# A change to a kernel

A Trainium2 kernel in Tile for eight cores. Each change is traced through the code before it is run; then its result is given, and at the end why.

## The inputs

From the reference program:

~~~python
kernel_name = 'mk_seq_preln_d1_jaxref_r4_45ac32'
~~~

The reference program's inputs, by name, type and shape, before any split over the cores:

~~~text
L0_attn_x: bfloat16 [2, 2048, 256]
L0_attn_W_B: bfloat16 [16, 256]
L0_attn_W_C: bfloat16 [16, 256]
L0_attn_W_dt1: bfloat16 [64, 256]
L0_attn_W_dt2: bfloat16 [256, 64]
L0_attn_b_dt2: bfloat16 [256]
L0_attn_log_A: bfloat16 [256, 16]
L0_attn_D_skip: bfloat16 [256]
L0_ffn_Wr: bfloat16 [256, 8]
L0_ffn_br: bfloat16 [8]
L0_ffn_W1: bfloat16 [8, 256, 1024]
L0_ffn_b1: bfloat16 [8, 1024]
L0_ffn_W2: bfloat16 [8, 1024, 256]
L0_ffn_b2: bfloat16 [8, 256]
~~~

## The kernel

This version passes the check below.

~~~python
from contextlib import ExitStack
import concourse.bass as bass
import concourse.tile as tile
from concourse import mybir
from concourse.kernels.custom_comms.mesh import tile_mesh_allgather_device
A = mybir.ActivationFunctionType
OP = mybir.AluOpType
AX = mybir.AxisListType
F32 = mybir.dt.float32
F16 = mybir.dt.float16
BF = mybir.dt.bfloat16
PSUM = bass.MemoryType.PSUM
GROUP = [list(range(8))]
A2A = "R P S F -> S P R F"
T, D, N, R, E, H = 2048, 256, 16, 64, 8, 1024
NB = 4
TB = T // NB
KB = TB // 128
CAP = 128
QUARTER = ("core_b", "hbm")
def input_shard_spec():
    return {
        "L0_attn_x": ("core_a", None, None),
        "L0_attn_W_dt2": (QUARTER, None),
        "L0_attn_b_dt2": (QUARTER,),
        "L0_attn_log_A": (QUARTER, None),
        "L0_attn_D_skip": (QUARTER,),
    }
def bc(ap, axis, n):
    v = ap.unsqueeze(axis)
    return v.broadcast_to([n if i == axis else d for i, d in enumerate(v.shape)])
def kernel(tc, ins, outs):
    nc = tc.nc
    out = outs[0]
    x = ins["L0_attn_x"]
    V, S, G, PE = nc.vector, nc.scalar, nc.gpsimd, nc.tensor
    with (
        tc.tile_pool(name="const", bufs=1) as cp,
        tc.tile_pool(name="wts", bufs=1) as wp,
        tc.tile_pool(name="keep", bufs=1) as kp,
    ):
        xt = [kp.tile([128, KB, D], BF, name=f"xt{j}") for j in range(NB)]
        xo = [kp.tile([128, KB, 64], BF, name=f"xo{j}") for j in range(NB)]
        wst = cp.tile([96, D], BF, name="wst")
        wd2 = cp.tile([64, R], BF, name="wd2")
        la = cp.tile([128, N], BF, name="la")
        lat = cp.tile([8, 128], BF, name="lat")
        wd2T = cp.tile([65, 128], BF, name="wd2T")
        dsk = cp.tile([64, 1], BF, name="dsk")
        logA = ins["L0_attn_log_A"]
        S.preload_act_table_set("natural_log_exp_and_others")
        xsrc = x[0, :, :].rearrange("(j k p) d -> j p k d", j=NB, p=128)
        nc.sync.dma_start(out=xt[0][:, 0:2], in_=xsrc[0][:, 0:2])
        nc.sync.dma_start(out=xt[0][:, 2:4], in_=xsrc[0][:, 2:4])
        nc.scalar.dma_start(out=wst[0:16, :], in_=ins["L0_attn_W_B"][:, :])
        nc.scalar.dma_start(out=wst[16:32, :], in_=ins["L0_attn_W_C"][:, :])
        nc.scalar.dma_start(out=wst[32:96, :], in_=ins["L0_attn_W_dt1"][:, :])
        nc.scalar.dma_start(out=wd2[:], in_=ins["L0_attn_W_dt2"][:, :])
        nc.scalar.dma_start(out=la[0:64, :], in_=logA[:, :])
        nc.scalar.dma_start(out=la[64:128, :], in_=logA[:, :])
        pid = nc.sync.partition_id()
        dq = pid % 4
        def load_xo(j):
            src = x[0, j * TB:(j + 1) * TB, bass.ds(dq * 64, 64)].rearrange("(k p) d -> p k d", p=128)
            nc.sync.dma_start(out=xo[j][:], in_=src)
        load_xo(0)
        nc.sync.dma_start(out=wd2T[64:65, 0:64], in_=ins["L0_attn_b_dt2"][None, :])
        nc.sync.dma_start(out=wd2T[64:65, 64:128], in_=ins["L0_attn_b_dt2"][None, :])
        nc.sync.dma_start(out=lat[:], in_=logA[:, :].flatten().rearrange("(i p) -> i p", p=128))
        nc.sync.dma_start(out=dsk[:], in_=ins["L0_attn_D_skip"][:].unsqueeze(1))
        nc.sync.dma_start(out=xt[1][:], in_=xsrc[1])
        load_xo(1)
        ones = cp.tile([128, 128], F32, name="ones")
        idf = cp.tile([128, 128], F32, name="idf")
        G.memset(ones[:], 1.0)
        G.affine_select(out=idf[:], in_=ones[:], compare_op=OP.is_equal, fill=0.0, base=0,
                        pattern=[[-1, 128]], channel_multiplier=1)
        idb = cp.tile([128, 128], BF, name="idb")
        idh = cp.tile([128, 128], F16, name="idh")
        nidh = cp.tile([128, 128], F16, name="nidh")
        G.tensor_copy(idh[:], idf[:])
        G.tensor_copy(idb[:], idf[:])
        eps = cp.tile([128, 1], F32, name="eps")
        V.memset(eps[:], 1e-5)
        wbr = cp.tile([128, 2, 128], BF, name="wbr")
        wcr = cp.tile([128, 2, 128], BF, name="wcr")
        wd1T = cp.tile([128, 2, R], BF, name="wd1T")
        selA = cp.tile([128, 64, N], F16, name="selA")
        ysel = cp.tile([128, 8, 128], F16, name="ysel")
        ninv = cp.tile([128, 128], F16, name="ninv")
        d1 = [kp.tile([65, TB], BF, name=f"d1{j}") for j in range(2)]
        for j in range(2):
            V.memset(d1[j][64:65, :], 1.0)
        V.memset(ysel[:], 0.0)
        V.memset(ninv[:], 0.0)
        w_all = [kp.tile([128, 2 + T], F16, name=f"w_all{i}") for i in range(8)]
        for i in range(8):
            G.memset(w_all[i][:, 0:2], 0.0)
        xd = [kp.tile([128, TB], F16, name=f"xd{j}") for j in range(2)]
        x1 = kp.tile([128, NB, D], F32, name="x1")
        xn2 = kp.tile([128, NB, D], F16, name="xn2")
        oh = kp.tile([128, NB, E], F16, name="oh")
        wr = cp.tile([128, 2, E], BF, name="wr")
        wrf = cp.tile([128, 2, E], F32, name="wrf")
        brb = cp.tile([128, E], BF, name="brb")
        iota8 = cp.tile([128, E], F32, name="iota8")
        G.iota(iota8[:], pattern=[[1, E]], base=0, channel_multiplier=0, allow_small_or_imprecise_dtypes=True)
        w1 = wp.tile([128, E, 2, H], BF, name="w1")
        w2 = wp.tile([128, E, 8, D], BF, name="w2")
        b1p = wp.tile([128, H], BF, name="b1p")
        b2p = wp.tile([128, D], BF, name="b2p")
        G.memset(b1p[:], 0.0)
        G.memset(b2p[:], 0.0)
        def load_expert(e):
            nc.sync.dma_start(out=w1[:, e], in_=ins["L0_ffn_W1"][e].rearrange("(k p) h -> p k h", p=128))
            nc.sync.dma_start(out=w2[:, e], in_=ins["L0_ffn_W2"][e].rearrange("(k p) d -> p k d", p=128))
        with (
            tc.tile_pool(name="wk", bufs=2) as wk,
            tc.tile_pool(name="hot", bufs=4) as hot,
            tc.tile_pool(name="ptp", bufs=1, space=PSUM) as ptp,
            tc.tile_pool(name="pdw", bufs=2, space=PSUM) as pdw,
            ExitStack() as sched,
        ):
            sched.enter_context(tc.manual_schedule())
            def wprep1():
                p = ptp.tile([128, 2, 96], BF, name="pw", tag="tp")
                for k in range(2):
                    PE.transpose(p[:, k, :], wst[:, k * 128:(k + 1) * 128], idb[0:96, 0:96])
                S.copy(wd1T[:], p[:, :, 32:96])
                for k in range(2):
                    S.copy(wbr[:, k].rearrange("p (r n) -> p r n", n=N), bc(p[:, k, 0:16], 1, 8))
                for k in range(2):
                    S.copy(wcr[:, k].rearrange("p (r n) -> p r n", n=N), bc(p[:, k, 16:32], 1, 8))
                p = ptp.tile([64, 64], BF, name="pw2", tag="pj", bufs=2)
                PE.transpose(p[:], wd2[:], idb[0:64, 0:64])
                S.copy(wd2T[0:64, 0:128].rearrange("p (a r) -> p a r", a=2), bc(p[:], 1, 2))
            Aq = cp.tile([128, N], F32, name="Aq")
            nA = cp.tile([128, N], F32, name="nA")
            inv = cp.tile([64, N], F32, name="inv")
            Ap = cp.tile([128, 8], F32, name="Ap")
            d8 = cp.tile([128, 8], F32, name="d8")
            def wprep2():
                S.activation(Aq[:], la[:], A.Exp)
                V.tensor_scalar(nA[:], Aq[:], -1.0, None, OP.mult)
                for h in range(2):
                    o = slice(64 * h, 64 * h + 64)
                    V.tensor_tensor(selA[o], bc(idf[o, o], 2, N), bc(nA[o], 1, 64), OP.mult)
            def wprep3():
                G.tensor_scalar(nidh[:], idf[:], -1.0, None, OP.mult)
                p = ptp.tile([128, 8], BF, name="pw4", tag="py")
                PE.transpose(p[:], lat[:], idb[0:8, 0:8])
                S.activation(Ap[:], p[:], A.Exp)
                V.tensor_scalar(Ap[:], Ap[:], -1.0, 1e-8, OP.mult, OP.add)
                V.reciprocal(Ap[:], Ap[:])
                V.tensor_reduce(d8[:], idf[:].rearrange("p (a n) -> p a n", n=N), AX.X, OP.add)
                for i in range(8):
                    G.tensor_scalar(ysel[:, i, 8 * i:8 * i + 8], d8[:], Ap[:, i:i + 1], None, OP.mult)
                V.tensor_scalar(inv[:], Aq[0:64], -1.0, 1e-8, OP.mult, OP.add)
                V.reciprocal(inv[:], inv[:])
                V.tensor_scalar(inv[:], inv[:], -1.0, None, OP.mult)
                p = ptp.tile([16, 64], F32, name="pw3", tag="py")
                PE.transpose(p[:], inv[:], idf[0:64, 0:64])
                S.copy(ninv[0:16, 0:64], p[:])
            blk = [dict() for _ in range(NB)]
            def p0(j, ks):
                B = blk[j]
                if ks[0] == 0:
                    B["st"] = wk.tile([128, KB, 6], F32, name="st")
                    B["mv"] = wk.tile([128, KB, 2], F32, name="mv")
                for k in ks:
                    V.bn_stats(B["st"][:, k], xt[j][:, k])
                for k in ks:
                    V.bn_aggr(B["mv"][:, k], B["st"][:, k])
            def p1(j):
                B = blk[j]
                B["rs"] = rs = wk.tile([128, KB], F32, name="rs")
                B["nm"] = nm = wk.tile([128, KB], F32, name="nm")
                S.activation(rs[:], B["mv"][:, :, 1], A.Ln, bias=eps[:])
                S.activation(rs[:], rs[:], A.Exp, scale=-0.5)
                V.scalar_tensor_tensor(nm[:], B["mv"][:, :, 0], -1.0, rs[:], OP.mult, OP.mult)
            def p2(j):
                B = blk[j]
                B["xn"] = wk.tile([128, KB, D], F16, name="xn")
                B["xon"] = wk.tile([128, KB, 64], F16, name="xon")
                rs, nm = B["rs"], B["nm"]
                for k in range(KB):
                    S.activation(B["xon"][:, k], xo[j][:, k], A.Identity, bias=nm[:, k:k + 1], scale=rs[:, k:k + 1])
                for k in range(KB):
                    if j == 0:
                        V.tensor_scalar(B["xn"][:, k], xt[j][:, k], rs[:, k:k + 1], nm[:, k:k + 1], OP.mult, OP.add)
                    else:
                        S.activation(B["xn"][:, k], xt[j][:, k], A.Identity, bias=nm[:, k:k + 1], scale=rs[:, k:k + 1])
            def p3(j):
                B = blk[j]
                po = ptp.tile([64, TB], F16, name="po", tag="pj", bufs=2)
                for k in range(KB):
                    PE.transpose(po[:, k * 128:(k + 1) * 128], B["xon"][:, k], idh[:])
                B["xoT"] = wk.tile([64, TB], F16, name="xoT")
                S.copy(B["xoT"][:], po[:])
                B["xrep"] = wk.tile([128, 8, TB], F16, name="xrep")
                for i in range(8):
                    nc.sync.dma_start(out=B["xrep"][:, i], in_=bc(B["xoT"][8 * i:8 * i + 8, :], 1, 16))
                pt = ptp.tile([128, 2, TB], F16, name="pt", tag="tp")
                for h in range(2):
                    for k in range(KB):
                        PE.transpose(pt[:, h, k * 128:(k + 1) * 128], B["xn"][:, k, h * 128:(h + 1) * 128], idh[:])
                B["xnT"] = wk.tile([128, 2, TB], F16, name="xnT")
                for h in range(2):
                    (V.tensor_copy if j == 0 and h else S.copy)(B["xnT"][:, h], pt[:, h])
            def loads(j):
                if j + 2 < NB:
                    nc.sync.dma_start(out=xt[j + 2][:], in_=xsrc[j + 2])
                    load_xo(j + 2)
                if j == 0:
                    nc.sync.dma_start(out=wr[:], in_=ins["L0_ffn_Wr"][:, :].rearrange("(k p) e -> p k e", p=128))
                    nc.sync.dma_start(out=brb[:], in_=ins["L0_ffn_br"][:].partition_broadcast(128))
                    nc.sync.dma_start(out=b1p[0:8, :], in_=ins["L0_ffn_b1"][:, :])
                    nc.sync.dma_start(out=b2p[0:8, :], in_=ins["L0_ffn_b2"][:, :])
                    V.tensor_copy(wrf[:], wr[:])
                load_expert(2 * j)
                load_expert(2 * j + 1)
            def p4(j):
                B = blk[j]
                pd = ptp.tile([64, TB], F32, name="pd", tag="pj", bufs=2)
                for k in range(2):
                    PE.matmul(pd[:], wd1T[:, k], B["xnT"][:, k], start=k == 0, stop=k == 1)
                B["d1"] = d1[j % 2]
                S.copy(B["d1"][0:64], pd[:])
            def proj(j, wsrc, name):
                B = blk[j]
                pb = ptp.tile([128, TB], F32, name="pb", tag="pj", bufs=2)
                for k in range(2):
                    PE.matmul(pb[:], wsrc[:, k], B["xnT"][:, k], start=k == 0, stop=k == 1)
                B[name] = wk.tile([128, TB], F16, name=name)
                S.copy(B[name][:], pb[:])
            def p5(j):
                B = blk[j]
                pr = ptp.tile([128, TB], F32, name="pr", tag="tp")
                PE.matmul(pr[:], wd2T[:], B["d1"][:], start=True, stop=True)
                B["xd"] = xd[j % 2]
                ab = wk.tile([128, TB], F32, name="ab")
                S.activation(ab[64:128], pr[64:128], A.Abs)
                S.activation(B["xd"][0:64], pr[0:64], A.Relu)
                S.activation(ab[64:128], ab[64:128], A.Exp, scale=-1.0)
                S.activation(B["xd"][64:128], ab[64:128], A.Ln, bias=1.0)
            def p7(j):
                B = blk[j]
                CB = wk.tile([128, TB], F16, name="CB")
                (V if j == 0 else G).tensor_tensor(CB[:], B["Br"][:], B["Cr"][:], OP.mult)
                B["CB"] = CB
            def p8(j):
                B = blk[j]
                pc = ptp.tile([128, TB], F32, name="pc", tag="tp")
                PE.matmul(pc[:], ninv[:], B["CB"][:], start=True, stop=True)
                B["m"] = wk.tile([64, TB], F16, name="m")
                V.scalar_tensor_tensor(B["m"][:], pc[0:64], dsk[:], B["xoT"][:], OP.add, OP.mult)
            stp = [dict() for _ in range(8 * NB)]
            def st_w(s):
                j, i = divmod(s, 8)
                o = 2 + j * TB
                (V if s < 4 else G).tensor_tensor(w_all[i][:, o:o + TB], blk[j]["xrep"][:, i], blk[j]["Br"][:], OP.mult)
            def st_pa(s):
                j, i = divmod(s, 8)
                pa = pdw.tile([128, TB], F32, name="pa")
                PE.matmul(pa[:], selA[:, 8 * i:8 * i + 8, :].rearrange("p a n -> p (a n)"), blk[j]["xd"][:], start=True, stop=True)
                stp[s]["a"] = hot.tile([128, TB], F32, name="a")
                S.activation(stp[s]["a"][:], pa[:], A.Exp)
            def st_dw(s):
                j, i = divmod(s, 8)
                o = 2 + j * TB
                stp[s]["pw"] = pw = pdw.tile([128, TB], F32, name="pw")
                PE.matmul(pw[:], idh[:], w_all[i][:, o:o + TB], start=True, stop=False)
                PE.matmul(pw[:], nidh[:], w_all[i][:, o - 1:o - 1 + TB], start=False, stop=True)
            def st_scan(s):
                j, i = divmod(s, 8)
                g = wk.tile([128, TB], F16, name=f"g{i}")
                stp[s]["g"] = g
                V.tensor_tensor_scan(g[:], stp[s]["pw"][:], stp[s]["a"][:],
                                     0.0 if j == 0 else stp[s - 8]["g"][:, TB - 1:TB], OP.add, OP.mult)
            def st_q(s):
                j, i = divmod(s, 8)
                stp[s]["q"] = hot.tile([128, TB], F16, name="q")
                (G if i in (2, 5) else V).tensor_tensor(stp[s]["q"][:], stp[s]["g"][:], blk[j]["Cr"][:], OP.mult)
            def st_y(s):
                j, i = divmod(s, 8)
                if i == 0:
                    blk[j]["py"] = ptp.tile([128, TB], F32, name="py", tag="py")
                py = blk[j]["py"]
                PE.matmul(py[:], ysel[:, i], stp[s]["q"][:], start=i == 0, stop=i == 7)
                if i == 0:
                    for k in range(KB):
                        PE.matmul(py[0:64, k * 128:(k + 1) * 128], xo[j][:, k], idb[:], start=False, stop=False, skip_group_check=True)
                    PE.matmul(py[:], idh[0:64, :], blk[j]["m"][:], start=False, stop=False)
            def fin(j):
                B = blk[j]
                snd = wk.tile([64, 8, 64], F16, name="snd")
                S.copy(snd[:].rearrange("p a b -> p (a b)"), B["py"][0:64, :])
                B["snd"] = snd
            def open_a2a(j):
                B = blk[j]
                B["rcv"] = wk.tile([64, 8, 64], F16, name="rcv")
                B["ccx"] = tc.collective(replica_groups=GROUP, shared_outs=[B["rcv"][:]], sems=1)
                B["cc"] = B["ccx"].__enter__()
            def send_a2a(j):
                B = blk[j]
                inc = B["cc"].remote_dma_broadcast_einops(B["rcv"][:], B["snd"][:], remote_sem=B["cc"].sems[0],
                                                          rearrange=A2A)
                B["cc"].wait_inc(B["cc"].sems[0], inc, acquire=[B["rcv"][:]])
                B["ccx"].__exit__(None, None, None)
            def r0(j):
                B = blk[j]
                rp = wk.tile([64, 4, 2, 64], F16, name="rp")
                V.tensor_copy(rp[:], B["rcv"][:].rearrange("p (b q) t -> p q b t", q=4))
                px = ptp.tile([128, D], F16, name="px", tag="tp")
                for c in range(4):
                    PE.transpose(px[:, c * 64:(c + 1) * 64], rp[:, c].rearrange("p b t -> p (b t)"), idh[0:64, 0:64])
                S.copy(x1[:, j], px[:])
            def r1(j):
                B = blk[j]
                st2 = wk.tile([128, 6], F32, name="st2")
                B["mv2"] = mv2 = wk.tile([128, 2], F32, name="mv2")
                B["rs2"] = rs2 = wk.tile([128, 1], F32, name="rs2")
                V.bn_stats(st2[:], x1[:, j])
                V.bn_aggr(mv2[:], st2[:])
                S.activation(rs2[:], mv2[:, 1:2], A.Ln, bias=eps[:])
                S.activation(rs2[:], rs2[:], A.Exp, scale=-0.5)
            def r2(j):
                B = blk[j]
                B["xf"] = xf = wk.tile([128, D], F32, name="xf")
                V.tensor_scalar(xf[:], x1[:, j], B["mv2"][:, 0:1], B["rs2"][:], OP.subtract, OP.mult)
                S.copy(xn2[:, j], xf[:])
                pf = ptp.tile([128, 2, 128], F32, name="pf", tag="tp")
                for k in range(2):
                    PE.transpose(pf[:, k], xf[:, k * 128:(k + 1) * 128], idf[:])
                B["xfT"] = wk.tile([128, 2, 128], F32, name="xfT")
                S.copy(B["xfT"][:], pf[:])
            def r3(j):
                B = blk[j]
                pl = ptp.tile([128, E], F32, name="pl", tag="tp")
                for k in range(2):
                    PE.matmul(pl[:], B["xfT"][:, k], wrf[:, k], start=k == 0, stop=k == 1)
                lg = wk.tile([128, E], F32, name="lg")
                V.tensor_tensor(lg[:], pl[:], brb[:], OP.add)
                mx = wk.tile([128, 8], F32, name="mx")
                mi = wk.tile([128, 8], mybir.dt.uint32, name="mi")
                V.max(mx[:], lg[:])
                V.max_index(mi[:], mx[:], lg[:])
                mf = wk.tile([128, 1], F32, name="mf")
                V.tensor_copy(mf[:], mi[:, 0:1])
                V.tensor_scalar(oh[:, j], iota8[:], mf[:], None, OP.is_equal)
            def route(j):
                return [lambda: r0(j), lambda: r1(j), lambda: r2(j), lambda: r3(j)]
            todo = {}
            def at(s, f, *args):
                todo.setdefault(s, []).append(lambda: f(*args))
            for j in range(NB):
                o = 8 * j
                if j:
                    n = [0, 0, 1, 1, 2, 2, 3, 3, 4, 4, 5, 3] if j == 1 else [o + k for k in (-14, -13, -12, -11, -10, -9, -8, -7, -6, -5, -3, -8)]
                    at(n[0], p0, j, [0, 1])
                    at(n[1], p0, j, [2, 3])
                    at(n[2], p1, j)
                    at(n[3], p2, j)
                    at(n[4], p3, j)
                    at(n[5], p4, j)
                    at(n[6], proj, j, wbr, "Br")
                    at(n[7], p5, j)
                    at(n[8], proj, j, wcr, "Cr")
                    at(n[9], p7, j)
                    at(n[10], p8, j)
                    at(n[11], loads, j)
                at(o + 4, open_a2a, j)
                at(o + 10, fin, j)
                at(o + 11, send_a2a, j)
                at(o + 14, r0, j)
                at(o + 15, r1, j)
                at(o + 16, r2, j)
                at(o + 17, r3, j)
            NS = 8 * NB
            stages = ((3, st_w), (2, st_pa), (1, st_dw), (0, st_scan), (-1, st_q), (-3, st_y))
            p0(0, [0, 1])
            p0(0, [2, 3])
            p1(0)
            p2(0)
            wprep1()
            p3(0)
            p4(0)
            wprep2()
            p5(0)
            proj(0, wbr, "Br")
            st_w(0)
            st_w(1)
            st_pa(0)
            wprep3()
            st_w(2)
            st_dw(0)
            st_pa(1)
            proj(0, wcr, "Cr")
            loads(0)
            todo.setdefault(1, []).extend([lambda: p7(0)])
            todo.setdefault(2, []).extend([lambda: p8(0)])
            for s in range(0, NS + 18):
                for off, f in stages:
                    if max(0, off) <= s + off < NS:
                        f(s + off)
                for f in todo.get(s, []):
                    f()
        with (
            tc.tile_pool(name="mk", bufs=1) as mk,
            tc.tile_pool(name="mw", bufs=2) as mw,
        ):
            iot = mk.tile([128, E * CAP], F16, name="iot")
            G.iota(iot[:], pattern=[[1, E * CAP]], base=0, channel_multiplier=0, allow_small_or_imprecise_dtypes=True)
            iop = mk.tile([128, E], F32, name="iop")
            G.iota(iop[:], pattern=[[CAP, E]], base=0, channel_multiplier=1, allow_small_or_imprecise_dtypes=True)
            ebase = mk.tile([128, E], F32, name="ebase")
            G.iota(ebase[:], pattern=[[CAP, E]], base=0, channel_multiplier=0, allow_small_or_imprecise_dtypes=True)
            tri = mk.tile([128, 128], F16, name="tri")
            onh = mk.tile([128, 128], F16, name="onh")
            V.memset(onh[:], 1.0)
            G.affine_select(out=tri[:], in_=onh[:], compare_op=OP.is_gt, fill=0.0, base=0,
                            pattern=[[1, 128]], channel_multiplier=-1)
            selb = mk.tile([128, E, 128], BF, name="selb")
            V.tensor_copy(selb[:], bc(idf[:, 0:8], 2, 128))
            pos = mk.tile([128, NB, E], F32, name="pos")
            rank = mk.tile([128, NB], F32, name="rank")
            eb = mk.tile([128, NB], F32, name="eb")
            ohT = mk.tile([128, NB, 128], BF, name="ohT")
            V.memset(ohT[:], 0.0)
            with tc.tile_pool(name="pr1", bufs=1, space=PSUM) as pr1:
                pp = pr1.tile([128, NB, E], F32, name="pp")
                for j in range(NB):
                    for k in range(j + 1):
                        PE.matmul(pp[:, j], tri[:] if k == j else onh[:], oh[:, k], start=k == 0, stop=k == j)
                tmp = mk.tile([128, NB, E], F32, name="tmp")
                V.tensor_tensor(tmp[:], pp[:], oh[:], OP.mult)
                V.tensor_reduce(rank[:], tmp[:], AX.X, OP.add)
                V.tensor_tensor(tmp[:], bc(ebase[:], 1, NB), oh[:], OP.mult)
                V.tensor_reduce(eb[:], tmp[:], AX.X, OP.add)
                po2 = pr1.tile([8, NB, 128], F16, name="po2")
                for j in range(NB):
                    PE.transpose(po2[:, j], oh[:, j], idh[:])
                V.tensor_copy(ohT[0:8], po2[:])
                pcn = pr1.tile([128, E], F32, name="pcn")
                for j in range(NB):
                    PE.matmul(pcn[:], onh[:], oh[:, j], start=j == 0, stop=j == NB - 1)
                cmx = mk.tile([128, 1], F32, name="cmx")
                V.tensor_reduce(cmx[:], pcn[:], AX.X, OP.max)
                cmi = mk.tile([128, 1], mybir.dt.int32, name="cmi")
                V.tensor_copy(cmi[:], cmx[:])
            y = mk.tile([128, NB, D], F32, name="y")
            def moe_round(rd):
                dest = mw.tile([128, NB], F32, name="dest")
                ok = mw.tile([128, NB], F32, name="ok")
                rr = mw.tile([128, NB], F32, name="rr")
                V.tensor_scalar(rr[:], rank[:], float(-rd * CAP), None, OP.add)
                V.tensor_scalar(ok[:], rr[:], 0.0, None, OP.is_lt)
                V.tensor_scalar(dest[:], rr[:], float(CAP), None, OP.is_ge)
                V.tensor_tensor(ok[:], ok[:], dest[:], OP.add)
                V.tensor_tensor(dest[:], rr[:], eb[:], OP.add)
                V.scalar_tensor_tensor(dest[:], ok[:], -4096.0, dest[:], OP.mult, OP.add)
                V.tensor_scalar(dest[:], dest[:], -1.0, None, OP.max)
                with tc.tile_pool(name=f"pg{rd}", bufs=2, space=PSUM) as pg:
                    perm = mw.tile([128, NB, E * CAP], F16, name="perm", bufs=1)
                    for j in range(NB):
                        V.tensor_scalar(perm[:, j], iot[:], dest[:, j:j + 1], None, OP.is_equal)
                    db = mw.tile([128, NB, 128], F16, name="db")
                    V.tensor_copy(db[:], bc(dest[:], 2, 128))
                    pdr = pg.tile([128, NB, 128], F32, name="pdr", bufs=1)
                    for j in range(NB):
                        PE.matmul(pdr[:, j], db[:, j], idh[:], start=True, stop=True)
                    drow = mw.tile([128, NB * 128], F16, name="drow")
                    S.copy(drow[:], pdr[:].rearrange("p a b -> p (a b)"))
                    permT = mw.tile([128, E, NB * 128], F16, name="permT", bufs=1)
                    for e in range(E):
                        V.tensor_scalar(permT[:, e], drow[:], iop[:, e:e + 1], None, OP.is_equal)
                    xs = mw.tile([128, 2, E * CAP], BF, name="xs")
                    for s in range(E * CAP // 512):
                        for h in range(2):
                            pxs = pg.tile([128, 512], F32, name="pxs", bufs=1)
                            for j in range(NB):
                                PE.matmul(pxs[:], xn2[:, j, h * 128:(h + 1) * 128], perm[:, j, s * 512:(s + 1) * 512],
                                          start=j == 0, stop=j == NB - 1)
                            (S.copy if h else V.tensor_copy)(xs[:, h, s * 512:(s + 1) * 512], pxs[:])
                    ys = mw.tile([128, E, D], F16, name="ys")
                    for e in range(E):
                        ph = pg.tile([128, 8, CAP], F32, name="ph")
                        for hb in range(8):
                            for k in range(2):
                                PE.matmul(ph[:, hb], w1[:, e, k, hb * 128:(hb + 1) * 128], xs[:, k, e * CAP:(e + 1) * CAP],
                                          start=k == 0, stop=False)
                            PE.matmul(ph[:, hb], b1p[:, hb * 128:(hb + 1) * 128], selb[:, e, 0:CAP], start=False, stop=True)
                        hg = mw.tile([128, 8, CAP], BF, name="hg")
                        S.activation(hg[:], ph[:], A.Gelu)
                        pys = pg.tile([128, D], F32, name="pys", bufs=1)
                        for hb in range(8):
                            PE.matmul(pys[:], hg[:, hb], w2[:, e, hb], start=hb == 0, stop=hb == 7)
                        V.tensor_copy(ys[:, e], pys[:])
                    for j in range(NB):
                        pu = pg.tile([128, D], F32, name="pu", bufs=1)
                        for e in range(E):
                            PE.matmul(pu[:], permT[:, e, j * 128:(j + 1) * 128], ys[:, e], start=e == 0,
                                      stop=(rd > 0 and e == E - 1))
                        if rd == 0:
                            PE.matmul(pu[:], ohT[:, j], b2p[:], start=False, stop=True)
                            V.tensor_tensor(y[:, j], pu[:], x1[:, j], OP.add)
                        else:
                            V.tensor_tensor(y[:, j], pu[:], y[:, j], OP.add)
            moe_round(0)
            yb = mk.tile([128, NB, D], BF, name="yb")
            ev = mk.tile([128, 8, NB, D], BF, name="ev")
            V.tensor_copy(yb[:], y[:])
            tile_mesh_allgather_device(tc, ev[:].rearrange("p r j d -> p r (j d)"), yb[:].rearrange("p j d -> p (j d)"),
                                       "R p f -> S p R f", replica_groups=GROUP)
            for b in range(2):
                for j in range(NB):
                    dst = out[b, j * TB:(j + 1) * TB, :].rearrange("(r i) d -> i r d", r=8)
                    (nc.sync if j % 2 else nc.scalar).dma_start(out=dst, in_=ev[b * 64:(b + 1) * 64, :, j, :])
~~~

## The check

Each version is built for the chip and then run in the instruction-level simulator with its race detector on. The run must end, and the outputs must be finite and agree with the reference within bounds. A version can fail by a data race, a semaphore race, a deadlock, NaN or inf, wrong values, a read of memory that it has not written, or a refusal by the build. The simulator fills memory that was never written with NaN and refuses most reads of bytes that still belong to an earlier tile. Tile gives a tile its slot at its first write; tiles of one tag take their slots in the order in which the code first writes them, while other ready work may be reordered; a deadlock over slots is found when the kernel is built.

## Change 1, to the kernel above

~~~diff
--- before.py
+++ after.py
@@ -2,7 +2,6 @@
 import concourse.bass as bass
 import concourse.tile as tile
 from concourse import mybir
-from concourse.kernels.custom_comms.mesh import tile_mesh_allgather_device
 A = mybir.ActivationFunctionType
 OP = mybir.AluOpType
 AX = mybir.AxisListType
@@ -56,8 +55,7 @@
         nc.scalar.dma_start(out=wst[16:32, :], in_=ins["L0_attn_W_C"][:, :])
         nc.scalar.dma_start(out=wst[32:96, :], in_=ins["L0_attn_W_dt1"][:, :])
         nc.scalar.dma_start(out=wd2[:], in_=ins["L0_attn_W_dt2"][:, :])
-        nc.scalar.dma_start(out=la[0:64, :], in_=logA[:, :])
-        nc.scalar.dma_start(out=la[64:128, :], in_=logA[:, :])
+        nc.scalar.dma_start(out=xt[1][:], in_=xsrc[1])
         pid = nc.sync.partition_id()
         dq = pid % 4
         def load_xo(j):
@@ -68,7 +66,6 @@
         nc.sync.dma_start(out=wd2T[64:65, 64:128], in_=ins["L0_attn_b_dt2"][None, :])
         nc.sync.dma_start(out=lat[:], in_=logA[:, :].flatten().rearrange("(i p) -> i p", p=128))
         nc.sync.dma_start(out=dsk[:], in_=ins["L0_attn_D_skip"][:].unsqueeze(1))
-        nc.sync.dma_start(out=xt[1][:], in_=xsrc[1])
         load_xo(1)
         ones = cp.tile([128, 128], F32, name="ones")
         idf = cp.tile([128, 128], F32, name="idf")
@@ -78,8 +75,11 @@
         idb = cp.tile([128, 128], BF, name="idb")
         idh = cp.tile([128, 128], F16, name="idh")
         nidh = cp.tile([128, 128], F16, name="nidh")
+        G.dma_start(out=la[0:64, :], in_=logA[:, :])
+        G.dma_start(out=la[64:128, :], in_=logA[:, :])
+        G.tensor_copy(idb[:], idf[:])
         G.tensor_copy(idh[:], idf[:])
-        G.tensor_copy(idb[:], idf[:])
+        G.tensor_scalar(nidh[:], idf[:], -1.0, None, OP.mult)
         eps = cp.tile([128, 1], F32, name="eps")
         V.memset(eps[:], 1e-5)
         wbr = cp.tile([128, 2, 128], BF, name="wbr")
@@ -141,12 +141,11 @@
             d8 = cp.tile([128, 8], F32, name="d8")
             def wprep2():
                 S.activation(Aq[:], la[:], A.Exp)
-                V.tensor_scalar(nA[:], Aq[:], -1.0, None, OP.mult)
+                G.tensor_scalar(nA[:], Aq[:], -1.0, None, OP.mult)
                 for h in range(2):
                     o = slice(64 * h, 64 * h + 64)
-                    V.tensor_tensor(selA[o], bc(idf[o, o], 2, N), bc(nA[o], 1, 64), OP.mult)
+                    G.tensor_tensor(selA[o], bc(idf[o, o], 2, N), bc(nA[o], 1, 64), OP.mult)
             def wprep3():
-                G.tensor_scalar(nidh[:], idf[:], -1.0, None, OP.mult)
                 p = ptp.tile([128, 8], BF, name="pw4", tag="py")
                 PE.transpose(p[:], lat[:], idb[0:8, 0:8])
                 S.activation(Ap[:], p[:], A.Exp)
@@ -184,9 +183,10 @@
                 B["xon"] = wk.tile([128, KB, 64], F16, name="xon")
                 rs, nm = B["rs"], B["nm"]
                 for k in range(KB):
-                    S.activation(B["xon"][:, k], xo[j][:, k], A.Identity, bias=nm[:, k:k + 1], scale=rs[:, k:k + 1])
+                    (V if j < 2 else G).tensor_scalar(B["xon"][:, k], xo[j][:, k], rs[:, k:k + 1], nm[:, k:k + 1],
+                                                      OP.mult, OP.add)
                 for k in range(KB):
-                    if j == 0:
+                    if j < 2:
                         V.tensor_scalar(B["xn"][:, k], xt[j][:, k], rs[:, k:k + 1], nm[:, k:k + 1], OP.mult, OP.add)
                     else:
                         S.activation(B["xn"][:, k], xt[j][:, k], A.Identity, bias=nm[:, k:k + 1], scale=rs[:, k:k + 1])
@@ -232,7 +232,7 @@
                 for k in range(2):
                     PE.matmul(pb[:], wsrc[:, k], B["xnT"][:, k], start=k == 0, stop=k == 1)
                 B[name] = wk.tile([128, TB], F16, name=name)
-                S.copy(B[name][:], pb[:])
+                (V.tensor_copy if j == 0 and name == "Br" else S.copy)(B[name][:], pb[:])
             def p5(j):
                 B = blk[j]
                 pr = ptp.tile([128, TB], F32, name="pr", tag="tp")
@@ -240,9 +240,9 @@
                 B["xd"] = xd[j % 2]
                 ab = wk.tile([128, TB], F32, name="ab")
                 S.activation(ab[64:128], pr[64:128], A.Abs)
-                S.activation(B["xd"][0:64], pr[0:64], A.Relu)
                 S.activation(ab[64:128], ab[64:128], A.Exp, scale=-1.0)
                 S.activation(B["xd"][64:128], ab[64:128], A.Ln, bias=1.0)
+                S.activation(B["xd"][0:64], pr[0:64], A.Relu)
             def p7(j):
                 B = blk[j]
                 CB = wk.tile([128, TB], F16, name="CB")
@@ -356,7 +356,9 @@
             for j in range(NB):
                 o = 8 * j
                 if j:
-                    n = [0, 0, 1, 1, 2, 2, 3, 3, 4, 4, 5, 3] if j == 1 else [o + k for k in (-14, -13, -12, -11, -10, -9, -8, -7, -6, -5, -3, -8)]
+                    n = [o + k for k in (-14, -13, -12, -11, -10, -9, -8, -7, -6, -5, -3, -8)]
+                    if j == 1:
+                        n = [-1, -1, -1, -1, 0, 1, 2, 2, 3, 4, 5, 2]
                     at(n[0], p0, j, [0, 1])
                     at(n[1], p0, j, [2, 3])
                     at(n[2], p1, j)
@@ -380,22 +382,26 @@
             stages = ((3, st_w), (2, st_pa), (1, st_dw), (0, st_scan), (-1, st_q), (-3, st_y))
             p0(0, [0, 1])
             p0(0, [2, 3])
+            wprep1()
+            wprep2()
             p1(0)
             p2(0)
-            wprep1()
             p3(0)
             p4(0)
-            wprep2()
+            p0(1, [0, 1])
+            p0(1, [2, 3])
+            proj(0, wbr, "Br")
             p5(0)
-            proj(0, wbr, "Br")
             st_w(0)
             st_w(1)
+            p1(1)
+            p2(1)
             st_pa(0)
-            wprep3()
-            st_w(2)
             st_dw(0)
             st_pa(1)
+            st_w(2)
             proj(0, wcr, "Cr")
+            wprep3()
             loads(0)
             todo.setdefault(1, []).extend([lambda: p7(0)])
             todo.setdefault(2, []).extend([lambda: p8(0)])
@@ -448,7 +454,17 @@
                 V.tensor_reduce(cmx[:], pcn[:], AX.X, OP.max)
                 cmi = mk.tile([128, 1], mybir.dt.int32, name="cmi")
                 V.tensor_copy(cmi[:], cmx[:])
+            yb = [mk.tile([128, D], BF, name=f"yb{j}") for j in range(NB)]
+            ev = [mk.tile([128, 8, D], BF, name=f"ev{j}") for j in range(NB)]
             y = mk.tile([128, NB, D], F32, name="y")
+            def gather(cc, j):
+                V.tensor_copy(yb[j][:], y[:, j])
+                inc = cc.remote_dma_broadcast_einops(ev[j][:], yb[j][:], remote_sem=cc.sems[j],
+                                                     repeat="R p f -> S p R f")
+                cc.wait_inc(cc.sems[j], inc, acquire=[ev[j][:]])
+                for b in range(2):
+                    dst = out[b, j * TB:(j + 1) * TB, :].rearrange("(r i) d -> i r d", r=8)
+                    (nc.sync if b else nc.scalar).dma_start(out=dst, in_=ev[j][b * 64:(b + 1) * 64])
             def moe_round(rd):
                 dest = mw.tile([128, NB], F32, name="dest")
                 ok = mw.tile([128, NB], F32, name="ok")
@@ -506,13 +522,7 @@
                             V.tensor_tensor(y[:, j], pu[:], x1[:, j], OP.add)
                         else:
                             V.tensor_tensor(y[:, j], pu[:], y[:, j], OP.add)
-            moe_round(0)
-            yb = mk.tile([128, NB, D], BF, name="yb")
-            ev = mk.tile([128, 8, NB, D], BF, name="ev")
-            V.tensor_copy(yb[:], y[:])
-            tile_mesh_allgather_device(tc, ev[:].rearrange("p r j d -> p r (j d)"), yb[:].rearrange("p j d -> p (j d)"),
-                                       "R p f -> S p R f", replica_groups=GROUP)
-            for b in range(2):
+            with tc.collective(replica_groups=GROUP, shared_outs=[e[:] for e in ev], sems=NB) as cc:
+                moe_round(0)
                 for j in range(NB):
-                    dst = out[b, j * TB:(j + 1) * TB, :].rearrange("(r i) d -> i r d", r=8)
-                    (nc.sync if j % 2 else nc.scalar).dma_start(out=dst, in_=ev[b * 64:(b + 1) * 64, :, j, :])
+                    gather(cc, j)
~~~

### Trace

1. Hunks in order.
 - The import of `tile_mesh_allgather_device` goes.
 - `la` loads leave the scalar queue for G; `xt[1]` moves from the sync queue to the scalar queue.
 - `idb` is copied before `idh`, and `nidh` moves out of `wprep3` to the setup, on G.
 - `wprep2`: `nA` and `selA` move from V to G.
 - `p2`: `xon` moves from S to V (j<2) or G; `xn` uses V for j<2.
 - `proj`: V copies `Br` for block 0.
 - `p5`: the Relu goes last.
 - Schedule: block 1 gets `n = [-1,-1,-1,-1,0,1,2,2,3,4,5,2]`.
 - Prologue reordered (tags tp, pj, py), with `p0(1)`, `p1(1)`, `p2(1)` explicit.
 - Tail: `yb`, `ev` become four tiles each; one collective with four semaphores encloses `moe_round(0)` and four `gather` calls.

2. Import. Its only call, `tile_mesh_allgather_device(tc, ev...`, is deleted in the last hunk. No name dangles.

3. Loads. `G.dma_start(out=la[0:64, :], in_=logA[:, :])` and the 64:128 half fill all 128 partitions before `S.activation(Aq[:], la[:], A.Exp)`. The old issuer was scalar, a hardware queue that cannot cast, so the dtypes already match; the software queue takes a plain copy. `xt[1]` is written once, by `nc.scalar.dma_start(out=xt[1][:], in_=xsrc[1])`, and read by `p0(1)`, later in the code. Tile puts the completion wait on the reader.

4. Identities. `idf` is written by `affine_select`; `idb`, `idh`, `nidh` follow on G. First use of `idb` is `wprep1`, of `idh` is `p3(0)`, of `nidh` is `st_dw(0)`. Is `nidh` still written twice? No, the old line in `wprep3` is deleted. All operands are SBUF, legal for GpSimd.

5. `wprep2` on G. `nA` is SBUF F32, `idf[o, o]` and `nA[o]` are SBUF with the same partitions, output `selA[o]` is SBUF F16. For h=1 the shapes are [64, 64, 16] on each side, at partitions 64..127. The Trainium skill's GPSIMD page warns that consecutive Pool instructions are no barrier between cores; here each `selA` partition reads the same partition of `nA`, served by the same core, and Tile adds waits besides. First reader is `st_pa(0)`, traced after `wprep2()`.

6. `p2`. `rs` and `nm` are [128, KB] F32, so `rs[:, k:k+1]` is a per-partition scalar, the same form as `ysel` with `Ap[:, i:i + 1]` on G. `xo[j]` is SBUF bf16 and `xon` SBUF F16. No PSUM operand reaches G. The value is x·rs + nm, as the Identity activation gave. Only one tensor input exists, so the different-quadrant hang does not apply.

7. `proj` and `p5`. V reads `pb` in PSUM and writes SBUF F16, one PSUM input. In `p5` the Relu writes `xd[0:64]` from `pr[0:64]`; the Abs, Exp, Ln chain works on 64:128. The halves are disjoint, and `pr` keeps its slot until both readers end. All on S, so no new pair of engines touches that bank.

8. Block 1 placement. Does anything depend on key -1? The loop is `for s in range(0, NS + 18)`, so `todo[-1]` is never run. It holds `p0(1,[0,1])`, `p0(1,[2,3])`, `p1(1)`, `p2(1)`; each occurs explicitly in the prologue: two `p0(1, ...)` after `p4(0)`, then `p1(1)`, `p2(1)` after `st_w(1)`. Each runs exactly once. `blk[1]` thus holds `mv`, `rs`, `nm`, `xn`, `xon` before `p3(1)` at s=0.
 Then: s=1 `p4(1)`; s=2 Br, `p5(1)`, `loads(1)`; s=3 Cr; s=4 `p7(1)`; s=5 `p8(1)`. First use of block 1's data by the stages is `st_w(8)` at s=5 (xrep, Br), `st_pa(8)` at s=6 (xd[1]), `st_q(8)` at s=9 (Cr), `st_y(8)` at s=11 (m). Each producer is earlier.

9. Prologue order. At s=0 the stages run `st_w(3)`, `st_pa(2)`, `st_dw(1)`, `st_scan(0)`. The prologue gives st_w 0, 1, 2, st_pa 0, 1, st_dw 0: complete. `wprep3` now follows `proj(0, wcr)`; it writes `ninv`, whose first reader is `p8(0)` at s=2, and `ysel`, first read by `st_y(0)` at s=3. It reads `Aq`, written in `wprep2`. `p7(0)` at s=1 has Br and Cr.

10. Could the manual order deadlock over slots? A cycle needs a use of the old tile at or after the write that takes its slot.
 - tp, one slot: `wprep1`, pt(0), pr(0), then pt(1) at s=0, pr(1) and pc(0) at s=2. Each is drained within the function that makes it.
 - pj, two slots: pw2, po, pd, pb, pb, po(1): likewise drained.
 - py: pw4, pw3 drained in `wprep3`, then py(0) at s=3.
 - pdw: pa and pw, two each. pw(0) is read by scan(0) at s=0, before pw(2) is written at s=1.
 - hot `a`: the fifth, `st_pa(4)` at s=2, takes the slot read by scan(0) at s=0.
 - wk, two slots: block 2 starts at s=2 with `st`. xrep(2) comes at s=6; xrep(0)'s last reader is `st_w(7)` at s=4. Cr(2) comes at s=10; `st_q(7)` is at s=8. xoT(2) at s=6 follows `p8(0)` at s=2. xd[0] is rewritten at s=9, after `st_pa(7)` at s=5.
 With all waits pointing backwards in trace order, no cycle forms. PSUM stays 4+4=8 banks.

11. Engine neighbours. PE runs `st_dw(0)` before Cr; it waits on V's `st_w(0)`, which waits on the `xrep` DMAs and V's own Br copy. Those wait on S's `xoT` copy and PE's earlier Br matmuls. Neither needs a later PE instruction. V's `p2(1)` stands before `st_w(2)`; it waits on `xo[1]`, loaded without any dependence on V.

12. Tail shapes and space. `yb[j]` is [128, 256] bf16, 512 B; `ev[j]` is [128, 8, 256], 4096 B. Four of each make 2048 + 16384 B, exactly the old `yb` and `ev`. `repeat="R p f -> S p R f"` maps [p, f] from rank R to [p, R, f] everywhere, matching `ev[j]`. The same pattern string was passed to the removed helper; whether the method's keyword is `repeat` rests on lines not printed.

13. Tail semaphores. Can one send's increments satisfy another's wait? Send j uses `cc.sems[j]`, and `wait_inc(cc.sems[j], inc, acquire=[ev[j][:]])` waits on the same one. With `sems=NB` indices 0..3 are all valid and each has one send and one wait. The warning about two DMAs sharing one semaphore is avoided.

14. Tail data. Could a peer write `ev[j]` while `moe_round` on this core still uses those bytes? `ev` tiles are declared in `mk`, outside the PSUM pools and `mw`, and all four are in `shared_outs`; the round touches none. Earlier pools' bytes are released before Tile hands the slot over. `yb[j]` is separate per j, so no send's source is overwritten. `V.tensor_copy(yb[j][:], y[:, j])` reads `y[:, j]` after the add that writes it. The output DMA reads `ev[j]` after the acquiring wait.

15. Output indices. For b=1, j=3: `out[1, 1536:2048]` viewed as i=64, r=8, d=256; source `ev[3][64:128]` is [64, 8, 256]. This is the old `ev[b*64:..., :, j, :]`. The eight stores cover all rows.

16. Weighing. Slots, producers and semaphores all close. The riskiest new access is the peers' early writing of `ev[j]` during the round, closed by `shared_outs=[e[:] for e in ev]` and the per-j `wait_inc`. The residual doubt is how the builder treats a collective enclosing pools and reads of its shared outputs. The forecast is a pass.

Verdict before the run: it passes the check (chance of passing: 82 in 100).

### Result

The version passed the check.

## Why change 1 passed

A near version read memory that it had not written, or went out of bounds:

~~~text
concourse.bass_interp.WorkerFailure: Worker process crashed during simulation: 1 (exit code 1), 2 (exit code 1), 3 (exit code 1), 4 (exit code 1), 5 (exit code 1), 6 (exit code 1), 7 (exit code 1), 8 (exit code 1)
Worker 1 raised RuntimeError: Attempt to read data for sbuf tensor nidh_139 (id: 24) accessed memory that's uninitialized
(The other workers' errors are in this exception's `raised`, and on stderr.)
~~~

From that version to this one:

~~~diff
--- before.py
+++ after.py
@@ -80,4 +80,5 @@
         G.tensor_copy(idb[:], idf[:])
         G.tensor_copy(idh[:], idf[:])
+        G.tensor_scalar(nidh[:], idf[:], -1.0, None, OP.mult)
         eps = cp.tile([128, 1], F32, name="eps")
         V.memset(eps[:], 1e-5)
@@ -146,5 +147,4 @@
                     G.tensor_tensor(selA[o], bc(idf[o, o], 2, N), bc(nA[o], 1, 64), OP.mult)
             def wprep3():
-                G.tensor_scalar(nidh[:], idf[:], -1.0, None, OP.mult)
                 p = ptp.tile([128, 8], BF, name="pw4", tag="py")
                 PE.transpose(p[:], lat[:], idb[0:8, 0:8])
~~~

The easiest place to break is the prologue reorder. `st_dw(0)` issues `PE.matmul(pw[:], nidh[:], w_all[i][:, o - 1:o - 1 + TB], start=False, stop=True)`, and `wprep3()` now comes after `st_dw(0)`, `st_pa(1)`, `st_w(2)` and `proj(0, wcr, "Cr")`. In the kernel before the change, `wprep3()` stood ahead of `st_dw(0)`, so its `nidh` write was early enough. Now `G.tensor_scalar(nidh[:], idf[:], -1.0, None, OP.mult)` sits in the setup after `idb` and `idh`, before any use.

The near version kept that line inside `wprep3`. Its first read then came before its write in the code, so no earlier write existed for Tile to order the read behind. The message says `nidh_139` "accessed memory that's uninitialized"; it names the buffer but not the reader, likely the `nidh` matmul of `st_dw(0)`.

The rest of `wprep3` can be late: `ninv` is first read by `p8(0)` at s=2 and `ysel` by `st_y(0)` at s=3. The deciding rule, from the code and the message, is that a buffer must be written in the code before its first read.

The trace in hindsight. The forecast was right. Step 4 decided it, with step 9 for `ninv` and `ysel`: it placed the `nidh` write in the setup and its first use in `st_dw(0)`. Step 5 is false in "served by the same core": Pool cores count from the operand's start partition, so partition 64 is core 4's when `nA` is written from 0, and core 0's when `selA[64:128]` reads it. Ordering there rests on Tile's wait, also claimed in the step. Step 12 left the `repeat` keyword to unprinted lines, and step 16 the collective around pools; the pass settles both for the build and simulator. Behaviour on a chip was not run.

To carry over. When a preparation function is moved later in a hand-ordered prologue, check each buffer it writes separately against that buffer's first reader, and keep ahead of the reader any write that is needed sooner, as `nidh` was by `st_dw(0)`.
